# A change to a kernel

A Trainium2 kernel in raw Bass for eight cores. Each change is traced through the code before it is run; then its result is given, and at the end why.

## The inputs

From the reference program:

~~~python
kernel_name = 'mk_seq_preln_d1_jaxref_2048_b43df5'
~~~

The reference program's inputs, by name, type and shape, before any split over the cores:

~~~text
L0_attn_x: float32 [4, 4096, 2048]
L0_attn_Wq: float32 [2048, 2048]
L0_attn_bq: float32 [2048]
L0_attn_Wk: float32 [2048, 2048]
L0_attn_bk: float32 [2048]
L0_attn_Wv: float32 [2048, 2048]
L0_attn_bv: float32 [2048]
L0_attn_Wo: float32 [2048, 2048]
L0_attn_bo: float32 [2048]
L0_ffn_w_gate: float32 [8192, 2048]
L0_ffn_w_up: float32 [8192, 2048]
L0_ffn_w_down: float32 [2048, 8192]
~~~

## The kernel

This version passes the check below. Parts that the changes do not touch are left out, as marked.

~~~python
import numpy as np
from contextlib import ExitStack
import concourse.bass as bass
import concourse.mybir as mybir
from concourse.bass_utils import run_bass_kernel_spmd
F32 = mybir.dt.float32
BF16 = mybir.dt.bfloat16
FP8 = mybir.dt.float8e4
I32 = mybir.dt.int32
AF = mybir.ActivationFunctionType
ALU = mybir.AluOpType
AX = mybir.AxisListType
D = 2048
S = 4096
NH = 16
DH = 128
DF = 8192
OWN = 2048
NIC = D // 128
NW_OWN = OWN // 512
NW_KV = S // 512
NKB = S // 128
TWO_PI = 2.0 * np.pi
CH = float(np.round(TWO_PI * 2 ** 11) * 2.0 ** -11)
CM = float(np.round((TWO_PI - CH) * 2 ** 25) * 2.0 ** -25)
CL = float(np.round((TWO_PI - CH - CM) * 2 ** 39) * 2.0 ** -39)
CR = float(np.float32(TWO_PI - CH - CM - CL))
IH = float(np.float32(1.0 / TWO_PI))
IL = float(np.float32(1.0 / TWO_PI - IH))
PH = float(np.float32(np.pi / 2))
PM2 = float(np.float32(np.pi / 2 - PH))
PL2 = float(np.float32(np.pi / 2 - PH - PM2))
PIM = float(np.nextafter(np.float32(np.pi), np.float32(0.0)))
MAGIC = float(3 * 2 ** 51)
RND = float(3 * 2 ** 22)
SCALE = float(np.float32(1.0 / np.sqrt(128.0)))
class _RInst:
    __slots__ = ("incs",)
    def __init__(self):
        self.incs = []
    def then_inc(self, sem, val=1):
        self.incs.append((sem, val))
        return self
class Rec:
    FUSE = ("tensor_tensor", "tensor_scalar", "scalar_tensor_tensor", "tensor_copy",
            "tensor_reduce", "reciprocal", "memset", "activation")
    def __init__(self, name):
        self.name = name
        self.ops = []
        self.seen = {}
    def _op(self, meth, *a, **k):
        inst = _RInst()
        self.ops.append((meth, a, k, inst))
        return inst
    def __getattr__(self, meth):
        if meth.startswith("_") or meth in ("name", "ops", "seen", "replay"):
            raise AttributeError(meth)
        return lambda *a, **k: self._op(meth, *a, **k)
# ... lines 59 to 78 left out
    def __init__(self, h, name):
        self.h = h
        self.name = name
        self.v = 0
    def inc(self, inst, n=1):
        inst.then_inc(self.h, n)
        self.v += n
        return self.v
def build_program(upto=99):
    nc = bass.Bass("TRN2", target_bir_lowering=False)
    d_xkv = nc.dram_tensor("xkv", [S, D], F32, kind="ExternalInput")
    d_WqT = nc.dram_tensor("WqT", [D, D], F32, kind="ExternalInput")
    d_WkT = nc.dram_tensor("WkT", [D, D], F32, kind="ExternalInput")
    d_WvT = nc.dram_tensor("WvT", [D, D], F32, kind="ExternalInput")
    d_WoT = nc.dram_tensor("WoT", [D, D], F32, kind="ExternalInput")
    d_bqT = nc.dram_tensor("bqT", [128, NH], F32, kind="ExternalInput")
    d_bkT = nc.dram_tensor("bkT", [128, NH], F32, kind="ExternalInput")
    d_bqS = nc.dram_tensor("bqS", [128, NH], F32, kind="ExternalInput")
    d_bkS = nc.dram_tensor("bkS", [128, NH], F32, kind="ExternalInput")
    d_bvb = nc.dram_tensor("bvb", [128, D], F32, kind="ExternalInput")
    d_bob = nc.dram_tensor("bob", [128, D], F32, kind="ExternalInput")
    d_wgT = nc.dram_tensor("wgT", [D, DF], F32, kind="ExternalInput")
    d_wuT = nc.dram_tensor("wuT", [D, DF], F32, kind="ExternalInput")
    d_wdT = nc.dram_tensor("wdT", [DF, D], F32, kind="ExternalInput")
    d_qpos = nc.dram_tensor("qpos", [1, OWN], F32, kind="ExternalInput")
    d_pos = nc.dram_tensor("pos", [1, NKB + 128], F32, kind="ExternalInput")
    d_kpos = nc.dram_tensor("kpos", [128, NKB], F32, kind="ExternalInput")
    d_jcol = nc.dram_tensor("jcol", [128, 1], F32, kind="ExternalInput")
    d_sgn = nc.dram_tensor("sgn", [128, 1], F32, kind="ExternalInput")
    d_ident = nc.dram_tensor("ident", [128, 128], F32, kind="ExternalInput")
    d_out = nc.dram_tensor("out", [OWN, D], F32, kind="ExternalOutput")
    d_xlnkv = nc.dram_tensor("xlnkv", [S, D], BF16)
    d_qT = nc.dram_tensor("qTd", [D, OWN], BF16)
    d_kT = nc.dram_tensor("kTd", [D, S], BF16)
    d_v = nc.dram_tensor("vd", [NH, 128, NKB, 128], BF16)
    d_x1 = nc.dram_tensor("x1d", [OWN, D], F32)
    d_xint = nc.dram_tensor("xintd", [OWN, D], BF16)
    d_h = nc.dram_tensor("hd", [NW_OWN, DF // 512, 128, 2048], F32)
    d_wdt = nc.dram_tensor("wdtd", [4, 8, 128, 4096], FP8)
    Y = Rec("sync")
    T = Rec("tensor")
    V = Rec("vector")
    Sc = Rec("scalar")
    G = Rec("gpsimd")
    RECS = [Y, T, V, Sc, G]
    st = ExitStack()
    sems = []
    def mksem(name):
        s = Sem(st.enter_context(nc.semaphore(name)), name)
        sems.append(s)
        return s
    sT = mksem("sT")
    sV = mksem("sV")
    sS = mksem("sS")
    sG = mksem("sG")
    dm = {n: mksem("d_" + n) for n in
          ["misc", "x0", "x1", "xt0", "xt1", "w0", "st0", "st1", "q0", "q1",
           "kv0", "kv1", "c0", "c1", "h0", "h1", "o0", "o1", "p0", "p1",
           "g0", "g1", "u0", "u1", "dd0", "dd1", "wr0", "wr1", "wr2", "tn0",
           "tn1", "wa0", "wa1", "wb0", "wb1", "gx0", "gx1", "gs0", "gs1", "gi",
           "W0", "W1", "W2", "xl0", "xl1", "xl2", "ls0", "ls1", "bv", "bv1", "vs0", "vs1",
           "r0", "r1", "r2"] + [f"t{w}" for w in range(8)]}
    def wait(rec, *toks):
        for sem, val in toks:
            if val > rec.seen.get(sem.name, 0):
                rec.seen[sem.name] = val
                rec.wait_ge(sem.h, val)
    def barrier_all():
        for r in RECS:
            wait(r, *[(s, s.v) for s in sems])
    sb = lambda name, shape, dt: st.enter_context(nc.sbuf_tensor(name, shape, dt))
    g_ones_row = sb("g_ones_row", [1, 128], F32)
    g_ones_col = sb("g_ones_col", [128, 1], F32)
    g_ident = sb("g_ident", [128, 128], BF16)
    g_sxinv = sb("g_sxinv", [128, NW_OWN * 4], F32)
    g_rec127 = sb("g_rec127", [128, 1], F32)
    g_hamax = sb("g_hamax", [128, NW_OWN * 4], F32)
    wstats = {}
    for mi in range(3):
        wstats[mi] = (sb(f"p4a_swn{mi}", [128, 1], F32),
                      sb(f"p4a_tau{mi}", [128, 1], F32),
                      sb(f"p4a_ntau{mi}", [128, 1], F32))
    pA = st.enter_context(ExitStack())
    sbA = lambda name, shape, dt: pA.enter_context(nc.sbuf_tensor(name, shape, dt))
# ... lines 163 to 166 left out
    sb01 = lambda name, shape, dt: p01.enter_context(nc.sbuf_tensor(name, shape, dt))
# ... lines 168 to 179 left out
    big = [st.enter_context(nc.psum_tensor(f"big{i}", [128, 1024], F32)) for i in range(2)]
    pb = [big[i // 2][:, (i % 2) * 512:(i % 2 + 1) * 512] for i in range(4)]
    pb += [st.enter_context(nc.psum_tensor(f"pb{i}", [128, 512], F32))[:] for i in (4, 5)]
    prel = [(sT, 0)] * 8
    def vop(meth, *a, **k):
        wait(V, (sV, sV.v))
        return sV.inc(getattr(V, meth)(*a, **k))
    def sop(meth, *a, **k):
        wait(Sc, (sS, sS.v))
        return sS.inc(getattr(Sc, meth)(*a, **k))
    def gop(meth, *a, **k):
        wait(G, (sG, sG.v))
        return sG.inc(getattr(G, meth)(*a, **k))
    def top(meth, *a, **k):
        return sT.inc(getattr(T, meth)(*a, **k))
    gop("memset", g_ones_row[:], 1.0)
    gop("memset", g_ones_col[:], 1.0)
    gop("memset", g_onesb[:], 1.0)
    gop("memset", g_sel[:], 0.0)
    gop("memset", g_sel[:, 15:16], 1.0)
    gop("memset", g_Bd[:], 0.0)
    gop("memset", g_c10k[:], 10000.0)
    gop("memset", g_c127[:], 127.0)
    gop("memset", g_sxinv[:], 0.0)
    memtok = (sG, sG.v)
    with ExitStack() as p1:
        sb1 = lambda name, shape, dt: p1.enter_context(nc.sbuf_tensor(name, shape, dt))
        banks = pb + [p1.enter_context(nc.psum_tensor(f"p1b{i}", [128, 512], F32))[:]
                      for i in (6, 7)]
        xT = [sb1(f"p1_xT{w}", [128, NIC * 512], BF16) for w in range(NW_KV)]
        W0f, W1f, W2f = [sb1(f"p1_W{i}", [128, 4096], F32) for i in range(3)]
        R1 = sb1("p1_R1", [128, 6144], F32)
        bvt = sb1("p1_bv", [128, 512], F32)
        vo = [sb1(f"p1_vo{i}", [128, 512], BF16) for i in range(2)]
        lnS = sb1("p1_lnS", [128, 3 * 32], F32)
        wcol = sb1("p1_wcol", [128, 64], F32)
        wtot = sb1("p1_wtot", [128, 6], F32)
        wa_tot = sb1("p1_watot", [1, 1], F32)
        wat = [R1[:, 4096 + i * 1024:5120 + i * 1024] for i in range(2)]
        posr = W0f[0:1, 1792:1952]
        qposr = vo[0][0:1, 0:256].bitcast(F32)
        xsem = [dm["xl0"], dm["xl1"], dm["xl2"]]
        x7 = xT[7][:].bitcast(F32)
        xb = [R1[:, 0:2048], R1[:, 2048:4096], x7[:, 0:2048]]
        lnb = [R1[:, 4096:5120].bitcast(BF16), x7[:, 2048:3072].bitcast(BF16)]
        NEARLY = 24
        xslot = [b % 3 if b < NEARLY else b % 2 for b in range(NKB)]
        lslot = [b % 2 if b < NEARLY else 0 for b in range(NKB)]
        def x_load(b):
            xsem[xslot[b]].inc(Sc.dma_start(xb[xslot[b]], d_xkv.ap()[b * 128:(b + 1) * 128, :]),
                               16)
        def x_load_after(b):
            later = [c for c in range(b + 1, NKB) if xslot[c] == xslot[b]]
            if later:
                x_load(later[0])
        for b in range(3):
            x_load(b)
        for ap_d, t_s in [(d_jcol, g_jcol), (d_sgn, g_sgn), (d_bqT, g_bqT), (d_bkT, g_bkT),
                          (d_bqS, g_bqS), (d_bkS, g_bkS), (d_kpos, g_kpos)]:
            dm["misc"].inc(Y.dma_start(t_s[:], ap_d.ap()), 16)
        dm["misc"].inc(Y.dma_start(qposr, d_qpos.ap()[0:1, 0:128]), 16)
        bvsem = {0: dm["bv"], 1: dm["bv1"]}
        bvbuf = {0: R1[:, 5120:5632], 1: R1[:, 5632:6144], 2: bvt[:], 3: bvt[:]}
        def bv_load(g, *frees):
            wait(Y, *frees)
            bvsem[g % 2].inc(Y.dma_start(bvbuf[g], d_bvb.ap()[:, g * 512:(g + 1) * 512]), 16)
            return (bvsem[g % 2], bvsem[g % 2].v)
        bvtok = {g: bv_load(g) for g in range(2)}
        bvtok[2] = bv_load(2)
        misctok = (dm["misc"], dm["misc"].v)
        wld = [dm["W0"], dm["W1"], dm["W2"]]
        wtok = {}
        KQ = [(k, g) for k in ("k", "q") for g in range(8)]
        WV = [W0f, W1f, W2f, W1f]
        WSRC = {"v": d_WvT, "k": d_WkT, "q": d_WqT}
        wbuf = {("v", g): WV[g][:].bitcast(BF16) for g in range(4)}
        wsm = {("v", g): wld[(0, 1, 2, 1)[g]] for g in range(4)}
        for j, u in enumerate(KQ):
            o = ((j + 1) % 2) * 2048
            wbuf[u] = W0f[:, o:o + 2048].bitcast(BF16)
            wsm[u] = (wld[0], wld[2])[j % 2]
        def W_load(u, *frees):
            wait(G, *frees)
            cw = 512 if u[0] == "v" else 256
            for part in range(4):
                src = WSRC[u[0]].ap()[part * 512:(part + 1) * 512,
                                      u[1] * cw:(u[1] + 1) * cw].rearrange(
                    "(c p) o -> p c o", p=128)
                dst = wbuf[u][:, part * 4 * cw:(part + 1) * 4 * cw].rearrange(
                    "p (c o) -> p c o", c=4)
                wsm[u].inc(G.dma_start(dst, src), 16)
            wtok[u] = (wsm[u], wsm[u].v)
        W_load(("v", 0))
        W_load(("v", 1))
        dm["w0"].inc(G.dma_start(g_ident[:], d_ident.ap()), 16)
        identtok = (dm["w0"], dm["w0"].v)
        W_load(("v", 2))
        wait(V, memtok)
        vop("reciprocal", g_c127[:], g_c127[:])
        wait(T, (sV, sV.v), memtok)
        top("matmul", banks[7][:, 0:1], g_ones_row[:], g_c127[:], start=True, stop=True)
        wait(T, misctok)
        top("matmul", banks[6][:, 0:128], g_ones_row[:], qposr, start=True, stop=True)
        wait(V, (sT, sT.v), misctok)
        vop("tensor_copy", g_rec127[:], banks[7][:, 0:1])
        vop("tensor_scalar", g_mask2[:, 0:128], banks[6][:, 0:128], g_kpos[:, 0:1], None,
            ALU.is_ge)
        vop("tensor_scalar", g_mask2[:, 128:256], banks[6][:, 0:128], g_kpos[:, 4:5], None,
            ALU.is_ge)
        bankfree = {i: (sV, sV.v) for i in range(8)}
        lsem = [dm["ls0"], dm["ls1"]]
        lfree = [None, None]
        lntok = {}
        def ln_stats(b):
            sl = xslot[b]
            st3 = lnS[:, (b % 3) * 32:(b % 3 + 1) * 32]
            wait(V, (xsem[sl], xsem[sl].v))
            for i in range(4):
                sV.inc(V.bn_stats(st3[:, i * 6:(i + 1) * 6], xb[sl][:, i * 512:(i + 1) * 512]))
            vop("bn_aggr", st3[:, 24:26], st3[:, 0:24])
            vop("tensor_scalar", st3[:, 26:27], st3[:, 25:26], 1e-5, None, ALU.add)
            wait(Sc, (sV, sV.v))
            sop("activation", st3[:, 27:28], st3[:, 26:27], AF.Ln)
            sop("activation", st3[:, 28:29], st3[:, 27:28], AF.Exp, bias=0.0, scale=-0.5)
            return (sS, sS.v)
        def ln_norm(b, rtok):
            sl = xslot[b]
            so = lslot[b]
            st3 = lnS[:, (b % 3) * 32:(b % 3 + 1) * 32]
            wait(V, rtok)
            vop("scalar_tensor_tensor", st3[:, 29:30], st3[:, 24:25], -1.0, st3[:, 28:29],
                ALU.mult, ALU.mult)
            wait(Sc, (sV, sV.v))
            if lfree[so]:
                wait(Sc, lfree[so])
            sop("activation", lnb[so], xb[sl], AF.Identity, bias=st3[:, 29:30],
                scale=st3[:, 28:29])
            wait(Sc, (sS, sS.v))
            lsem[so].inc(Sc.dma_start(d_xlnkv.ap()[b * 128:(b + 1) * 128, :], lnb[so]), 16)
            lfree[so] = lntok[b] = (lsem[so], lsem[so].v)
            x_load_after(b)
        xttok = {}
        def xT_load(w):
            wait(Y, *[lntok[b] for b in range(4 * w, 4 * w + 4)])
            for ic in range(NIC):
                dm[f"t{w}"].inc(Y.dma_start(
                    xT[w][:, ic * 512:(ic + 1) * 512],
                    d_xlnkv.ap()[w * 512:(w + 1) * 512, ic * 128:(ic + 1) * 128],
                    transpose=True), 16)
            xttok[w] = (dm[f"t{w}"], dm[f"t{w}"].v)
        vsem = [dm["vs0"], dm["vs1"]]
        vfree = [None, None]
        nbank = [0]
        nvo = [0]
        vlast = {}
        def v_unit(b, g):
            w = b // 4
            bk = nbank[0] % 7
            nbank[0] += 1
            wb = wbuf[("v", g)]
            wait(T, wtok[("v", g)], xttok[w], bankfree[bk])
            for ic in range(NIC):
                m = T.matmul(banks[bk], xT[w][:, ic * 512 + (b % 4) * 128:
                                              ic * 512 + (b % 4 + 1) * 128],
                             wb[:, ic * 512:(ic + 1) * 512],
                             start=(ic == 0), stop=(ic == NIC - 1))
            sT.inc(m)
            vlast[g] = (sT, sT.v)
            e = nvo[0] % 2
            nvo[0] += 1
            wait(V, (sT, sT.v), bvtok[g])
            if vfree[e]:
                wait(V, vfree[e])
            sV.inc(V.tensor_tensor(vo[e][:], banks[bk], bvbuf[g], ALU.add))
            bankfree[bk] = (sV, sV.v)
            wait(Y, (sV, sV.v))
            vsem[e].inc(Y.dma_start(
                d_v.ap()[g * 4:(g + 1) * 4, :, b, :].rearrange("h p d -> p h d"),
                vo[e][:].rearrange("p (h d) -> p h d", h=4)), 16)
            vfree[e] = (vsem[e], vsem[e].v)
        VLAG = 8
        for b in range(NKB + VLAG):
            if b < NKB:
                rt = ln_stats(b)
            if b >= VLAG:
                for g in range(2):
                    v_unit(b - VLAG, g)
            if b < NKB:
                ln_norm(b, rt)
                if b % 4 == 3:
                    xT_load(b // 4)
        lnend = (sS, sS.v)
        W_load(("v", 3), vlast[1])
        W_load(("k", 0), vlast[0])
        items = []
        for mi, (wd, Rr, Cc) in enumerate([(d_wgT, D, DF), (d_wuT, D, DF), (d_wdT, DF, D)]):
            for ti in range(Rr // 128):
                for c in range(Cc // 1024):
                    items.append((mi, wd.ap()[ti * 128:(ti + 1) * 128, c * 1024:(c + 1) * 1024]))
        wsem = [dm["wb0"], dm["wb1"]]
        wfree = [(sV, sV.v)] * 2
        wi = [0]
        wpend = []
        def wa_load():
            k = wi[0]
            if k >= len(items):
                return
            wi[0] += 1
            sl = k % 2
            wait(Y, wfree[sl])
            wsem[sl].inc(Y.dma_start(wat[sl], items[k][1]), 16)
            wpend.append((k, (wsem[sl], wsem[sl].v)))
        def wa_reduce():
            if not wpend:
                return
            k, tok = wpend.pop(0)
            sl = k % 2
            j = k % 64
            if sl == 0:
                wait(V, tok, *([wcoltok[0]] if j == 0 and k else []))
                sV.inc(V.tensor_reduce(wcol[:, j // 2:j // 2 + 1], wat[sl], AX.X, ALU.add,
                                       apply_absolute_value=True))
                wfree[sl] = (sV, sV.v)
            else:
                wait(Sc, tok, *([wcoltok[0]] if j == 1 and k > 1 else []))
                sS.inc(Sc.activation(wat[sl], wat[sl], AF.Abs,
                                     accum_out=wcol[:, 32 + j // 2:33 + j // 2]))
                wfree[sl] = (sS, sS.v)
            if j == 63:
                wait(V, (sS, sS.v), (sV, sV.v))
                vop("tensor_reduce", wtot[:, k // 64:k // 64 + 1], wcol[:], AX.X, ALU.add)
                wcoltok[0] = (sV, sV.v)
            wa_load()
        wcoltok = [None]
        wa_n = [0]
        def wa_step():
            n = (wa_n[0] + 1) * 3 // 2 - wa_n[0] * 3 // 2
            wa_n[0] += 1
            for _ in range(n):
                wa_reduce()
        wa_load()
        wa_load()
        tt = [W0f[:, i * 320:(i + 1) * 320] for i in range(4)]
        tsm = W0f[:, 1280:1344]
        ttab = W0f[:, 1344:1664]
        tbase = W0f[:, 1664:1792]
        wait(Y, vlast[0])
        dm["misc"].inc(Y.dma_start(posr, d_pos.ap()), 16)
        postok = (dm["misc"], dm["misc"].v)
        hi, lo, w1, w2 = tt
        NT = NKB + 128
        def tables():
# ... lines 432 to 435 left out
            vop("tensor_scalar", tsm[0:1, 1:2], tsm[0:1, 0:1], -1.0 / 64.0, None, ALU.mult)
            bk = nbank[0] % 7
            nbank[0] += 1
            wait(T, (sV, sV.v), bankfree[bk], postok)
            top("matmul", banks[bk][:, 0:1], g_ones_row[:], tsm[0:1, 1:2], start=True, stop=True)
            top("matmul", banks[bk][:, 128:128 + NT], g_ones_row[:], posr, start=True,
# ... lines 442 to 484 left out
        def table_block(b, which):
            sinP, cosP = ttab[:, NKB:NT], ttab[:, NT + NKB:2 * NT]
            tab, c0 = (Ctab, 0) if which == 0 else (Stab, 64)
            out = tab[:, b * 128:(b + 1) * 128]
            vop("tensor_scalar", out, cosP, tbase[:, c0 + b:c0 + b + 1], None, ALU.mult)
            vop("scalar_tensor_tensor", out, sinP, tbase[:, c0 + 32 + b:c0 + 33 + b], out,
                ALU.mult, ALU.add)
# ... lines 492 to 544 left out
        def square():
            i, kind, h, w, nw, rtok, dtok = sqq.pop(0)
            e3 = i % 3
            wait(Sc, rtok, sqfree[e3])
            sS.inc(Sc.activation(sq[e3], ro[e3], AF.Square))
            rofree[e3] = [dtok, (sS, sS.v)]
            normq.append((i, kind, h, w, nw, (sS, sS.v)))
        def norm():
            i, kind, h, w, nw, stok = normq.pop(0)
            e3 = i % 3
            wait(T, stok)
            if w == 0:
                wait(T, pNfree[0])
            top("matmul", pN[0:16, :], g_sel[:, 15 - w:31 - w], sq[e3],
                start=(w == 0), stop=(w == nw - 1))
            sqfree[e3] = (sT, sT.v)
            if w == nw - 1:
                wait(V, (sT, sT.v))
                nm = nmk if kind == "k" else nmq
                vop("tensor_reduce", nm[0:16, h:h + 1], pN[0:16, :], AX.X, ALU.max)
                pNfree[0] = (sV, sV.v)
# ... lines 566 to 569 left out
        for gi, u in enumerate(KQ):
# ... lines 571 to 575 left out
            for hh in range(2):
                h = g * 2 + hh
                for w in range(nw):
                    xw = w if kind == "k" else 2 * w
                    bk = nbank[0] % 7
                    nbank[0] += 1
                    wait(T, wtok[u], bankfree[bk])
                    for ic in range(NIC):
                        m = T.matmul(banks[bk], wb[:, ic * 256 + hh * 128:
# ... lines 585 to 603 left out
            wlast[gi] = (sT, sT.v)
        while ropeq:
            rope_tail()
        while sqq:
            square()
        while normq:
            norm()
        while wpend:
            wa_reduce()
        for mi, (Rr, Cc) in enumerate([(D, DF), (D, DF), (DF, D)]):
            b_swn, b_tau, b_ntau = wstats[mi]
            wait(V, (sS, sS.v))
            vop("tensor_tensor", wtot[:, 2 * mi:2 * mi + 1], wtot[:, 2 * mi:2 * mi + 1],
                wtot[:, 2 * mi + 1:2 * mi + 2], ALU.add)
            wait(T, (sV, sV.v), bankfree[mi])
            top("matmul", banks[mi][0:1, 0:1], wtot[:, 2 * mi:2 * mi + 1], g_ones_col[:],
                start=True, stop=True)
            wait(V, (sT, sT.v))
            vop("tensor_scalar", wa_tot[:], banks[mi][0:1, 0:1], 1.0 / (Rr * Cc), 1e-5,
                ALU.mult, ALU.max)
            wait(T, (sV, sV.v))
            top("matmul", banks[mi][:, 0:1], g_ones_row[:], wa_tot[:], start=True, stop=True)
            wait(V, (sT, sT.v))
            vop("tensor_scalar", b_swn[:], banks[mi][:, 0:1], -1.0, None, ALU.mult)
            vop("tensor_scalar", b_tau[:], banks[mi][:, 0:1], 0.5, None, ALU.mult)
            vop("tensor_scalar", b_ntau[:], banks[mi][:, 0:1], -0.5, None, ALU.mult)
        identf = R1[:, 4096:4224]
        wait(V, identtok, *wfree)
        vop("tensor_copy", identf, g_ident[:])
        wait(T, (sV, sV.v), *[bankfree[b] for b in (3, 4)])
        for j, nm in enumerate((nmk, nmq)):
            sT.inc(T.transpose(banks[3 + j][:, 0:128], nm, identf))
            wait(V, (sT, sT.v))
            vop("tensor_reduce", g_nB[0:16, j:j + 1], banks[3 + j][0:16, 0:16], AX.X, ALU.max)
        wait(Sc, (sV, sV.v))
        sop("activation", g_nB[0:16, 0:2], g_nB[0:16, 0:2], AF.Ln)
        wait(V, (sS, sS.v))
        vop("tensor_tensor", g_nB[0:16, 2:3], g_nB[0:16, 0:1], g_nB[0:16, 1:2], ALU.add)
        wait(Sc, (sV, sV.v))
        sop("activation", g_nB[0:16, 3:4], g_nB[0:16, 2:3], AF.Exp, bias=0.0, scale=0.5)
        wait(V, (sS, sS.v))
        vop("tensor_scalar", g_Bd[0:16, :], g_ident[0:16, 0:16], g_nB[0:16, 3:4], -SCALE,
            ALU.mult, ALU.mult)
        wait(T, (sV, sV.v), bankfree[5])
        top("matmul", banks[5][:, 0:NH], ones128, g_Bd[:], start=True, stop=True)
        wait(V, (sT, sT.v))
# ... lines 650 to 654 left out
    NTB = OWN // 128
    with ExitStack() as p2:
        sb2 = lambda name, shape, dt: p2.enter_context(nc.sbuf_tensor(name, shape, dt))
        pb67 = [p2.enter_context(nc.psum_tensor(f"p2b{i}", [128, 512], F32)) for i in (6, 7)]
        psum_s, psum_o = pb67
        ctxp = [pb[4], pb[5]]
        Wosb = sb2("p2_Wo", [128, NIC * D], BF16)
        NKV = 3
        qTb = [sb2(f"p2_qT{i}", [128, 512], BF16) for i in range(NKV)]
        kTb = [sb2(f"p2_kT{i}", [128, S], BF16) for i in range(NKV)]
        vb = [sb2(f"p2_v{i}", [128, S], BF16) for i in range(NKV)]
        NEB = 4
        LAG = 3
        Eb = [sb2(f"p2_E{i}", [128, 1024], BF16) for i in range(NEB)]
        rinv = [sb2(f"p2_rinv{i}", [128, 512], F32) for i in range(2)]
        ctxT = [sb2(f"p2_ctxT{i}", [128, NH * 512], BF16) for i in range(2)]
        xres = [sb2(f"p2_xr{i}", [128, D], F32) for i in range(2)]
        x1b = [sb2(f"p2_x1{i}", [128, D], F32) for i in range(2)]
        xib = sb2("p2_xi", [128, D], BF16)
        bst = sb2("p2_bst", [128, 24], F32)
        bag = [sb2(f"p2_bag{i}", [128, 2], F32) for i in range(2)]
        rs = [sb2(f"p2_rs{i}", [128, 1], F32) for i in range(2)]
        cw = [sb2(f"p2_cw{i}", [128, 1], F32) for i in range(6)]
        g_bob = sb2("p2_bob", [128, D], F32)
        dm["misc"].inc(Y.dma_start(g_bob[:], d_bob.ap()), 16)
        bobtok = (dm["misc"], dm["misc"].v)
        wsem = dm["w0"]
        for part in range(4):
            rows = d_WoT.ap()[part * 512:(part + 1) * 512, :].rearrange(
                "(c p) o -> p c o", p=128)
            dst3 = Wosb[:, part * 4 * D:(part + 1) * 4 * D].rearrange(
                "p (c o) -> p c o", c=4)
            wsem.inc(G.dma_start(dst3, rows), 16)
# ... lines 688 to 691 left out
        def load_head(n):
            if n >= len(heads):
                return
            t, h = heads[n]
            sl = n % NKV
            if hfree[sl]:
                wait(Y, hfree[sl])
            W = 1024 * (t + 1)
            hsem[sl].inc(Y.dma_start(qTb[sl][:], d_qT.ap()[h * 128:(h + 1) * 128,
                                                           t * 512:(t + 1) * 512]), 16)
            hsem[sl].inc(Y.dma_start(kTb[sl][:, :W], d_kT.ap()[h * 128:(h + 1) * 128, :W]), 16)
            hsem[sl].inc(Y.dma_start(
                vb[sl][:, :W], d_v.ap()[h].rearrange("p k d -> p (k d)")[:, :W]), 16)
            htok.append((hsem[sl], hsem[sl].v))
        load_head(0)
        load_head(1)
        load_head(2)
        def pairs_of(t):
            diag = [(8 * t + j, 8 * t + 4 + j, j * 128) for j in range(4)]
            return diag + [(2 * i, 2 * i + 1, None) for i in range(4 * t)]
        scfree = [(sS, 0), (sS, 0)]
        Efree = [None] * NEB
        sumfree = [(sS, 0)]
        ctxfree = [(sV, 0), (sV, 0)]
        ctxTfree = [None, None]
        ctxdone = {}
# ... lines 718 to 726 left out
        def xr_load(tb):
# ... lines 728 to 734 left out
            def add_bo():
                wait(V, tok, bobtok)
                xrtok[tb] = (sV, vop("tensor_tensor", xres[sl][:], xres[sl][:], g_bob[:],
                                     ALU.add))
            return add_bo
        def ln2(tb):
# ... lines 741 to 745 left out
            def store_x1():
                wait(G, (sV, sV.v))
                x1sem[sl].inc(G.dma_start(d_x1.ap()[tb * 128:(tb + 1) * 128, :], x1[:]), 16)
            def stats(i):
                def f():
                    if i == 0:
                        store_x1()
                    vop("bn_stats", bst[:, i * 6:(i + 1) * 6], x1[:, i * 512:(i + 1) * 512])
                return f
            def aggr():
                vop("bn_aggr", bag[sl][:], bst[:])
                vop("tensor_scalar", rs[sl][:], var, 1e-5, None, ALU.add)
                wait(Sc, (sV, sV.v))
                sop("activation", rs[sl][:], rs[sl][:], AF.Ln)
                sop("activation", rs[sl][:], rs[sl][:], AF.Exp, bias=0.0, scale=-0.5)
            def fmax():
                vop("tensor_reduce", mx, x1[:], AX.X, ALU.max)
            def fmin():
                vop("tensor_reduce", mn, x1[:], AX.X, ALU.min)
            def cols():
                vop("tensor_tensor", a, mx, mean, ALU.subtract)
                vop("tensor_tensor", b, mean, mn, ALU.subtract)
                vop("tensor_tensor", a, a, b, ALU.max)
                wait(V, (sS, sS.v))
                vop("tensor_tensor", a, a, rs[sl][:], ALU.mult)
                vop("tensor_scalar", a, a, 1e-5, None, ALU.max)
                vop("tensor_scalar", g_sxinv[:, tb:tb + 1], a, g_rec127[:], None, ALU.mult)
                vop("reciprocal", b, g_sxinv[:, tb:tb + 1])
                vop("tensor_tensor", s6, rs[sl][:], b, ALU.mult)
                vop("tensor_tensor", s7, mean, s6, ALU.mult)
                vop("tensor_scalar", s7, s7, -1.0, None, ALU.mult)
            def scale():
                wait(V, (x1sem[sl], x1sem[sl].v))
                vop("tensor_scalar", x1[:], x1[:], s6, s7, ALU.mult, ALU.add)
            def rnd():
                wait(V, *xifree)
                vop("tensor_scalar", xib[:], x1[:], RND, -RND, ALU.add, ALU.add)
                x1free[sl] = [(sV, sV.v)]
                wait(G, (sV, sV.v))
                xisem.inc(G.dma_start(d_xint.ap()[tb * 128:(tb + 1) * 128, :], xib[:]), 16)
                xifree[:] = [(xisem, xisem.v)]
            return [stats(0), stats(1), stats(2), stats(3), aggr, fmax, fmin, cols, scale, rnd]
        def wo_group(w, g, bank):
            tbl, dmc = g // 4, g % 4
            tb = w * 4 + tbl
            def mm(c):
                def f():
                    if c == 0:
                        wait(T, (wsem, wsem.v), ctxdone[(w, NH - 1)])
                        if bank in wofree:
                            wait(T, wofree[bank])
                    m = T.matmul(WOB[bank],
                                 ctxT[w % 2][:, c * 512 + tbl * 128:c * 512 + (tbl + 1) * 128],
# ... lines 799 to 806 left out
            def evac():
                if tb not in xrtok:
                    pend.pop(tb)()
                wait(V, (sT, sT.v), xrtok[tb], *(x1free[tb % 2] if dmc == 0 else []))
                vop("tensor_tensor", x1b[tb % 2][:, dmc * 512:(dmc + 1) * 512], WOB[bank],
                    xres[tb % 2][:, dmc * 512:(dmc + 1) * 512], ALU.add)
# ... lines 813 to 820 left out
        WOB = {0: psum_o[:], 1: pb[0], 2: pb[1], 3: pb[2], 4: pb[3]}
# ... lines 822 to 830 left out
        def consume(g):
            n, t, h, i, np_, (ka, kb, c0) = steps[g]
            sl = n % NKV
            e = g % NEB
            cx = ctxp[n % 2]
            wait(T, done[g])
            if i == 0:
                wait(T, ctxfree[n % 2])
            for half, kk in enumerate((ka, kb)):
                lo = c0 or 0
                T.matmul(cx[:, lo:512], vb[sl][:, kk * 128:(kk + 1) * 128],
                         Eb[e][:, half * 512 + lo:(half + 1) * 512],
                         start=(i == 0 and half == 0), stop=(i == np_ - 1 and half == 1))
            if i == 0:
                wait(T, sumfree[0])
            for half in range(2):
                lo = c0 or 0
                m = T.matmul(psum_s[:, lo:512], g_onesb[:],
                             Eb[e][:, half * 512 + lo:(half + 1) * 512],
                             start=(i == 0 and half == 0), stop=(i == np_ - 1 and half == 1))
            sT.inc(m)
            Efree[e] = (sT, sT.v)
            if i == np_ - 1:
                hfree[sl] = (sT, sT.v)
                epi.append((n, t, h, (sT, sT.v)))
        def epilogue():
            n, t, h, tok = epi.pop(0)
            r = rinv[n % 2]
            wait(Sc, tok)
            wait(Sc, ctxfree[n % 2])
            sop("activation", r[:], psum_s[:], AF.Identity)
            sumfree[0] = (sS, sS.v)
            wait(V, (sS, sS.v))
            vop("reciprocal", r[:], r[:])
            if h == 0 and ctxTfree[t % 2]:
                wait(V, ctxTfree[t % 2])
            vop("tensor_tensor", ctxT[t % 2][:, h * 512:(h + 1) * 512], ctxp[n % 2], r[:],
                ALU.mult)
            ctxfree[n % 2] = ctxdone[(t, h)] = (sV, sV.v)
            load_head(n + NKV)
        for g in range(len(steps) + LAG):
            if g < len(steps):
# ... lines 873 to 895 left out
                dst = Eb[e][:].rearrange("p (b q) -> p b q", b=2)[:, :, lo:512]
                sop("activation", dst, src, AF.Exp, bias=g_negB[:, h:h + 1], scale=SCALE)
                scfree[g % 2] = (sS, sS.v)
                etok = (sS, sS.v)
                if c0 is not None:
# ... lines 901 to 904 left out
                    etok = (sV, sV.v)
                done.append(etok)
                for _ in range(fillrate):
                    if fillq:
                        fillq.pop(0)()
            if g >= LAG:
                consume(g - LAG)
            if epi:
                epilogue()
            if vq and (g >= len(steps) or steps[g][5][2] is None):
                vq.pop(0)()
        while vq:
            vq.pop(0)()
        wofree.update({b: scfree[0] for b in (1, 2)})
        wofree.update({b: scfree[1] for b in (3, 4)})
        for g in range(16):
            for f in wo_group(3, g, g % 5):
                f()
            if g % 4 == 3:
                while vq:
                    vq.pop(0)()
        barrier_all()
    pA.close()
    if upto == 4:
        return nc, st, RECS
    swn_g, tau_g, ntau_g = wstats[0]
    swn_u, tau_u, ntau_u = wstats[1]
    swn_d, tau_d, ntau_d = wstats[2]
    NFW = DF // 512
    NTOK = OWN // 128
    with ExitStack() as p4:
        sb4 = lambda name, shape, dt: p4.enter_context(nc.sbuf_tensor(name, shape, dt))
        pbx = pb + [p4.enter_context(nc.psum_tensor(f"p4b{i}", [128, 512], F32))
# ... lines 938 to 948 left out
        vop("tensor_scalar", colu[:], g_sxinv[:, :NTOK], swn_u[:], None, ALU.mult)
        def row_of(col, bank, frees):
            for b in range(4):
                d = diag[b % 2]
                vop("tensor_scalar", d[:], identf[:], col[:, b:b + 1], None, ALU.mult)
                wait(T, (sV, sV.v), (sG, sG.v), *(frees if b == 0 else []))
                top("matmul", pbx[bank][:, b * 128:(b + 1) * 128], ones128[:], d[:],
                    start=True, stop=True)
                wait(V, (sT, sT.v))
            return (sT, sT.v)
        with ExitStack() as p4f:
            sbf = lambda name, shape, dt: p4f.enter_context(nc.sbuf_tensor(name, shape, dt))
# ... lines 961 to 983 left out
            job = [0]
            def w_load(src, k):
                sl = k % 3
                if wlfree[sl]:
                    wait(Y, wlfree[sl])
                wlsem[sl].inc(Y.dma_start(wfb[sl][:].rearrange("p (c o) -> p c o", c=src.shape[1])
                                          if len(src.shape) == 3 else wfb[sl][:], src), 16)
                return (wlsem[sl], wlsem[sl].v)
            def tern_a(k, ltok, tau):
                wait(V, ltok, (sV, sV.v))
                vop("tensor_scalar", wpb[:], wfb[k % 3][:], tau[:], None, ALU.is_gt)
            def tern_b(k, out, ntau, free):
                if free:
                    wait(V, free)
                vop("scalar_tensor_tensor", out, wfb[k % 3][:], ntau[:], wpb[:],
                    ALU.is_lt, ALU.subtract, saturate=False)
                wlfree[k % 3] = (sV, sV.v)
# ... lines 1001 to 1017 left out
            def feed_load():
                if queue:
                    k = job[0]
                    job[0] += 1
                    j = queue.pop(0)
                    loaded.append((k, j, w_load(j[0], k)))
            stripefree = [None, None]
            def tern_first():
                k, (src, out, tau, ntau, ti), ltok = loaded[0]
                tern_a(k, ltok, tau)
# ... lines 1028 to 1060 left out
            def row_max():
                e, w, tok = late.pop(0)
                ha = hacc[:, w * 512:(w + 1) * 512]
                wait(V, tok, accfree[w])
                sV.inc(V.tensor_tensor(ha, ha, abb[e][:], ALU.max))
                abfree[e] = accfree[w] = (sV, sV.v)
            for fw in range(NFW):
# ... lines 1068 to 1072 left out
                for fs in range(4):
                    for w in range(NW_OWN):
                        i = n[0]
                        n[0] += 1
                        bg, bu = i % 4, 4 + i % 4
                        wait(T, xtok[w], sttok[fw], bankfree[bg])
                        for ic in range(NIC):
                            mm = T.matmul(pbx[bg][:],
# ... lines 1081 to 1084 left out
                        gtok = (sT, sT.inc(mm))
                        wait(T, bankfree[bu])
                        for ic in range(NIC):
                            mm = T.matmul(pbx[bu][:],
# ... lines 1089 to 1114 left out
                        hs.inc(Y.dma_start(d_h.ap()[w, fw, :, fs * 512:(fs + 1) * 512],
                                           h[:]), 16)
                        wait(Sc, htok, *(abfree[e:e + 1] if i > 1 else []))
                        sS.inc(Sc.activation(abb[e][:], h[:], AF.Abs))
                        hfree[i % 3] = [(hs, hs.v), (sS, sS.v)]
# ... lines 1120 to 1126 left out
        sbd = lambda name, shape, dt: p4.enter_context(nc.sbuf_tensor(name, shape, dt))
# ... lines 1128 to 1157 left out
        lsem = [dm["h0"], dm["h1"], dm["dd0"]]
        lfree = [None] * 3
        qtok = {}
        downdone = {}
        QG = [(w, g) for w in range(NW_OWN) for g in range(16)]
        ql = []
        def q_load(k):
            if k >= len(QG):
                return
            w, g = QG[k]
            sl = k % 3
            if lfree[sl]:
                wait(Y, lfree[sl])
            lsem[sl].inc(Y.dma_start(hst[sl][:], d_h.ap()[w, g]), 16)
            ql.append((lsem[sl], lsem[sl].v))
# ... lines 1173 to 1189 left out
        def wd_load(k):
            if k >= len(wq):
                return
            w, dmc, c = wq[k]
            sl = k % 3
            if wdfree2[sl]:
                wait(Y, wdfree2[sl])
            wdsem[sl].inc(Y.dma_start(wds[sl][:], d_wdt.ap()[dmc, c]), 16)
            wl.append((wdsem[sl], wdsem[sl].v))
# ... lines 1199 to 1264 left out
def _finalize(nc, st, RECS):
    with nc.Block() as block:
        block.sync(lambda e: RECS[0].replay(e))
        block.tensor(lambda e: RECS[1].replay(e))
        block.vector(lambda e: RECS[2].replay(e))
        block.scalar(lambda e: RECS[3].replay(e))
        block.gpsimd(lambda e: RECS[4].replay(e))
    st.close()
    return nc
def build(upto=99):
    nc, st, RECS = build_program(upto)
    return _finalize(nc, st, RECS)
def own_index(par):
    return np.concatenate([np.arange(128 * g, 128 * (g + 1)) for g in range(par, NKB, 2)])
def kv_index(par):
    blocks = []
    for t in range(NW_OWN):
        for q in (par, 1 - par):
            blocks += [8 * t + 2 * j + q for j in range(4)]
    return np.concatenate([np.arange(128 * g, 128 * (g + 1)) for g in blocks])
def host_inputs(inputs):
# ... lines 1286 to 1291 left out
    bk = np.asarray(inputs["L0_attn_bk"], np.float32)
    bv = np.asarray(inputs["L0_attn_bv"], np.float32)
# ... lines 1294 to 1297 left out
    half = np.concatenate([np.arange(0, 128, 2), np.arange(1, 128, 2)])
# ... lines 1299 to 1313 left out
    jcol = np.tile(np.arange(64, dtype=np.float32), 2).reshape(128, 1)
# ... lines 1315 to 1331 left out
def kernel(**inputs):
    in_maps = host_inputs(inputs)
    nc = build()
    res = run_bass_kernel_spmd(nc, in_maps, core_ids=list(range(8)))
    out = np.empty((4, S, D), np.float32)
    for c in range(8):
        b, par = c // 2, c % 2
        out[b, own_index(par)] = np.asarray(res.results[c]["out"])
    return out
~~~

## The check

Each version is built for the chip and then run in the instruction-level simulator with its race detector on. The run must end, and the outputs must be finite and agree with the reference within bounds. A version can fail by a data race, a semaphore race, a deadlock, NaN or inf, wrong values, a read of memory that it has not written, or a refusal by the build. The simulator fills memory that was never written with NaN and refuses most reads of bytes that still belong to an earlier tile.

## Change 1, to the kernel above

~~~diff
--- before.py
+++ after.py
@@ -202,6 +202,18 @@
     gop("memset", g_c127[:], 127.0)
     gop("memset", g_sxinv[:], 0.0)
     memtok = (sG, sG.v)
+    def mean_of(mi, col, bank, free, tot):
+        b_swn, b_tau, b_ntau = wstats[mi]
+        wait(T, (sV, sV.v), free)
+        top("matmul", bank[0:1, 0:1], col, g_ones_col[:], start=True, stop=True)
+        wait(V, (sT, sT.v))
+        vop("tensor_scalar", tot[:], bank[0:1, 0:1], 1.0 / (D * DF), 1e-5, ALU.mult, ALU.max)
+        wait(T, (sV, sV.v))
+        top("matmul", bank[:, 0:1], g_ones_row[:], tot[:], start=True, stop=True)
+        wait(V, (sT, sT.v))
+        vop("tensor_scalar", b_swn[:], bank[:, 0:1], -1.0, None, ALU.mult)
+        vop("tensor_scalar", b_tau[:], bank[:, 0:1], 0.5, None, ALU.mult)
+        vop("tensor_scalar", b_ntau[:], bank[:, 0:1], -0.5, None, ALU.mult)
     with ExitStack() as p1:
         sb1 = lambda name, shape, dt: p1.enter_context(nc.sbuf_tensor(name, shape, dt))
         banks = pb + [p1.enter_context(nc.psum_tensor(f"p1b{i}", [128, 512], F32))[:]
@@ -269,11 +281,10 @@
                     "p (c o) -> p c o", c=4)
                 wsm[u].inc(G.dma_start(dst, src), 16)
             wtok[u] = (wsm[u], wsm[u].v)
+        dm["w0"].inc(G.dma_start(g_ident[:], d_ident.ap()), 16)
+        identtok = (dm["w0"], dm["w0"].v)
         W_load(("v", 0))
         W_load(("v", 1))
-        dm["w0"].inc(G.dma_start(g_ident[:], d_ident.ap()), 16)
-        identtok = (dm["w0"], dm["w0"].v)
-        W_load(("v", 2))
         wait(V, memtok)
         vop("reciprocal", g_c127[:], g_c127[:])
         wait(T, (sV, sV.v), memtok)
@@ -287,9 +298,10 @@
         vop("tensor_scalar", g_mask2[:, 128:256], banks[6][:, 0:128], g_kpos[:, 4:5], None,
             ALU.is_ge)
         bankfree = {i: (sV, sV.v) for i in range(8)}
-        lsem = [dm["ls0"], dm["ls1"]]
         lfree = [None, None]
         lntok = {}
+        tbank = [banks[6].bitcast(BF16), banks[7].bitcast(BF16)]
+        tfree = [bankfree[6], bankfree[7]]
         def ln_stats(b):
             sl = xslot[b]
             st3 = lnS[:, (b % 3) * 32:(b % 3 + 1) * 32]
@@ -314,19 +326,36 @@
                 wait(Sc, lfree[so])
             sop("activation", lnb[so], xb[sl], AF.Identity, bias=st3[:, 29:30],
                 scale=st3[:, 28:29])
-            wait(Sc, (sS, sS.v))
-            lsem[so].inc(Sc.dma_start(d_xlnkv.ap()[b * 128:(b + 1) * 128, :], lnb[so]), 16)
-            lfree[so] = lntok[b] = (lsem[so], lsem[so].v)
+            lntok[b] = (sS, sS.v)
+            wait(Sc, lntok[b])
             x_load_after(b)
         xttok = {}
-        def xT_load(w):
-            wait(Y, *[lntok[b] for b in range(4 * w, 4 * w + 4)])
-            for ic in range(NIC):
-                dm[f"t{w}"].inc(Y.dma_start(
-                    xT[w][:, ic * 512:(ic + 1) * 512],
-                    d_xlnkv.ap()[w * 512:(w + 1) * 512, ic * 128:(ic + 1) * 128],
-                    transpose=True), 16)
-            xttok[w] = (dm[f"t{w}"], dm[f"t{w}"].v)
+        def turn(b):
+            so = lslot[b]
+            x3 = xT[b // 4][:].rearrange("p (c t) -> p c t", c=NIC)
+            toks = []
+            wait(T, lntok[b], identtok)
+            for half in range(2):
+                wait(T, tfree[half])
+                for j in range(8):
+                    m = T.transpose(tbank[half][:, j * 128:(j + 1) * 128],
+                                    lnb[so][:, (half * 8 + j) * 128:(half * 8 + j + 1) * 128],
+                                    g_ident[:])
+                sT.inc(m)
+                dst = x3[:, half * 8:half * 8 + 8, (b % 4) * 128:(b % 4 + 1) * 128]
+                src = tbank[half].rearrange("p (c t) -> p c t", c=8)
+                if half == 0:
+                    wait(Sc, (sT, sT.v), *x7free[b // 4])
+                    sS.inc(Sc.activation(dst, src, AF.Identity))
+                    toks.append((sS, sS.v))
+                else:
+                    wait(V, (sT, sT.v), *x7free[b // 4])
+                    sV.inc(V.tensor_copy(dst, src))
+                    toks.append((sV, sV.v))
+                tfree[half] = toks[-1]
+            lfree[so] = (sT, sT.v)
+            xttok[b] = toks
+        x7free = {w: [] for w in range(NW_KV)}
         vsem = [dm["vs0"], dm["vs1"]]
         vfree = [None, None]
         nbank = [0]
@@ -334,10 +363,10 @@
         vlast = {}
         def v_unit(b, g):
             w = b // 4
-            bk = nbank[0] % 7
+            bk = nbank[0] % (6 if g < 2 else 7)
             nbank[0] += 1
             wb = wbuf[("v", g)]
-            wait(T, wtok[("v", g)], xttok[w], bankfree[bk])
+            wait(T, wtok[("v", g)], *xttok[b], bankfree[bk])
             for ic in range(NIC):
                 m = T.matmul(banks[bk], xT[w][:, ic * 512 + (b % 4) * 128:
                                               ic * 512 + (b % 4 + 1) * 128],
@@ -357,22 +386,25 @@
                 d_v.ap()[g * 4:(g + 1) * 4, :, b, :].rearrange("h p d -> p h d"),
                 vo[e][:].rearrange("p (h d) -> p h d", h=4)), 16)
             vfree[e] = (vsem[e], vsem[e].v)
-        VLAG = 8
-        for b in range(NKB + VLAG):
+        for b in range(NKB + 2):
             if b < NKB:
                 rt = ln_stats(b)
-            if b >= VLAG:
+                ln_norm(b, rt)
+                if b == NKB - 5:
+                    x7free[7] = [(sS, sS.v), (sV, sV.v)]
+            if 1 <= b <= NKB:
+                turn(b - 1)
+            if b >= 2:
                 for g in range(2):
-                    v_unit(b - VLAG, g)
-            if b < NKB:
-                ln_norm(b, rt)
-                if b % 4 == 3:
-                    xT_load(b // 4)
+                    v_unit(b - 2, g)
+            if b == 10:
+                W_load(("v", 2), (sT, sT.v))
+        bankfree[6], bankfree[7] = tfree
         lnend = (sS, sS.v)
         W_load(("v", 3), vlast[1])
         W_load(("k", 0), vlast[0])
         items = []
-        for mi, (wd, Rr, Cc) in enumerate([(d_wgT, D, DF), (d_wuT, D, DF), (d_wdT, DF, D)]):
+        for mi, (wd, Rr, Cc) in enumerate([(d_wgT, D, DF), (d_wuT, D, DF)]):
             for ti in range(Rr // 128):
                 for c in range(Cc // 1024):
                     items.append((mi, wd.ap()[ti * 128:(ti + 1) * 128, c * 1024:(c + 1) * 1024]))
@@ -411,12 +443,8 @@
                 wcoltok[0] = (sV, sV.v)
             wa_load()
         wcoltok = [None]
-        wa_n = [0]
         def wa_step():
-            n = (wa_n[0] + 1) * 3 // 2 - wa_n[0] * 3 // 2
-            wa_n[0] += 1
-            for _ in range(n):
-                wa_reduce()
+            wa_reduce()
         wa_load()
         wa_load()
         tt = [W0f[:, i * 320:(i + 1) * 320] for i in range(4)]
@@ -610,23 +638,11 @@
             norm()
         while wpend:
             wa_reduce()
-        for mi, (Rr, Cc) in enumerate([(D, DF), (D, DF), (DF, D)]):
-            b_swn, b_tau, b_ntau = wstats[mi]
-            wait(V, (sS, sS.v))
+        wait(V, (sS, sS.v))
+        for mi in range(2):
             vop("tensor_tensor", wtot[:, 2 * mi:2 * mi + 1], wtot[:, 2 * mi:2 * mi + 1],
                 wtot[:, 2 * mi + 1:2 * mi + 2], ALU.add)
-            wait(T, (sV, sV.v), bankfree[mi])
-            top("matmul", banks[mi][0:1, 0:1], wtot[:, 2 * mi:2 * mi + 1], g_ones_col[:],
-                start=True, stop=True)
-            wait(V, (sT, sT.v))
-            vop("tensor_scalar", wa_tot[:], banks[mi][0:1, 0:1], 1.0 / (Rr * Cc), 1e-5,
-                ALU.mult, ALU.max)
-            wait(T, (sV, sV.v))
-            top("matmul", banks[mi][:, 0:1], g_ones_row[:], wa_tot[:], start=True, stop=True)
-            wait(V, (sT, sT.v))
-            vop("tensor_scalar", b_swn[:], banks[mi][:, 0:1], -1.0, None, ALU.mult)
-            vop("tensor_scalar", b_tau[:], banks[mi][:, 0:1], 0.5, None, ALU.mult)
-            vop("tensor_scalar", b_ntau[:], banks[mi][:, 0:1], -0.5, None, ALU.mult)
+            mean_of(mi, wtot[:, 2 * mi:2 * mi + 1], banks[mi], bankfree[mi], wa_tot)
         identf = R1[:, 4096:4224]
         wait(V, identtok, *wfree)
         vop("tensor_copy", identf, g_ident[:])
@@ -666,7 +682,7 @@
         NEB = 4
         LAG = 3
         Eb = [sb2(f"p2_E{i}", [128, 1024], BF16) for i in range(NEB)]
-        rinv = [sb2(f"p2_rinv{i}", [128, 512], F32) for i in range(2)]
+        rinv = sb2("p2_rinv", [128, 512], F32)
         ctxT = [sb2(f"p2_ctxT{i}", [128, NH * 512], BF16) for i in range(2)]
         xres = [sb2(f"p2_xr{i}", [128, D], F32) for i in range(2)]
         x1b = [sb2(f"p2_x1{i}", [128, D], F32) for i in range(2)]
@@ -678,6 +694,40 @@
         g_bob = sb2("p2_bob", [128, D], F32)
         dm["misc"].inc(Y.dma_start(g_bob[:], d_bob.ap()), 16)
         bobtok = (dm["misc"], dm["misc"].v)
+        WP = 512
+        wat = [sb2(f"p2_wa{i}", [128, WP], F32) for i in range(2)]
+        wcol = sb2("p2_wcol", [128, 32], F32)
+        wtot = sb2("p2_wtot", [128, DF * D // (128 * WP * 32)], F32)
+        wsum = sb2("p2_wsum", [128, 1], F32)
+        wone = sb2("p2_wone", [1, 1], F32)
+        wasem = [dm["wb0"], dm["wb1"]]
+        wafree = [None, None]
+        waq = [(ti, c) for ti in range(DF // 128) for c in range(D // WP)]
+        wapend = []
+        wan = [0]
+        def wa_load():
+            if waq:
+                ti, c = waq.pop(0)
+                sl = wan[0] % 2
+                if wafree[sl]:
+                    wait(Y, wafree[sl])
+                wasem[sl].inc(Y.dma_start(wat[sl][:], d_wdT.ap()[ti * 128:(ti + 1) * 128,
+                                                                 c * WP:(c + 1) * WP]), 16)
+                wapend.append((wan[0], (wasem[sl], wasem[sl].v)))
+                wan[0] += 1
+        def wa_reduce():
+            if wapend:
+                k, tok = wapend.pop(0)
+                wait(V, tok)
+                j = k % 32
+                if j == 0:
+                    wait(V, (sV, sV.v))
+                sV.inc(V.tensor_reduce(wcol[:, j:j + 1], wat[k % 2][:], AX.X, ALU.add,
+                                       apply_absolute_value=True))
+                wafree[k % 2] = (sV, sV.v)
+                if j == 31:
+                    vop("tensor_reduce", wtot[:, k // 32:k // 32 + 1], wcol[:], AX.X, ALU.add)
+                wa_load()
         wsem = dm["w0"]
         for part in range(4):
             rows = d_WoT.ap()[part * 512:(part + 1) * 512, :].rearrange(
@@ -706,6 +756,8 @@
         load_head(0)
         load_head(1)
         load_head(2)
+        wa_load()
+        wa_load()
         def pairs_of(t):
             diag = [(8 * t + j, 8 * t + 4 + j, j * 128) for j in range(4)]
             return diag + [(2 * i, 2 * i + 1, None) for i in range(4 * t)]
@@ -855,9 +907,9 @@
                 epi.append((n, t, h, (sT, sT.v)))
         def epilogue():
             n, t, h, tok = epi.pop(0)
-            r = rinv[n % 2]
+            r = rinv
             wait(Sc, tok)
-            wait(Sc, ctxfree[n % 2])
+            wait(Sc, ctxfree[(n + 1) % 2])
             sop("activation", r[:], psum_s[:], AF.Identity)
             sumfree[0] = (sS, sS.v)
             wait(V, (sS, sS.v))
@@ -911,10 +963,16 @@
                 consume(g - LAG)
             if epi:
                 epilogue()
+            if g * 2 // 5 != (g + 1) * 2 // 5:
+                wa_reduce()
             if vq and (g >= len(steps) or steps[g][5][2] is None):
                 vq.pop(0)()
         while vq:
             vq.pop(0)()
+        while wapend:
+            wa_reduce()
+        vop("tensor_reduce", wsum[:], wtot[:], AX.X, ALU.add)
+        mean_of(2, wsum[:], psum_s, sumfree[0], wone)
         wofree.update({b: scfree[0] for b in (1, 2)})
         wofree.update({b: scfree[1] for b in (3, 4)})
         for g in range(16):
~~~

### Trace

1. The hunks, in order.
 - `mean_of` is new: two matmuls into column 0 of a bank, `wstats[mi]` written, sT and sV incremented.
 - The `g_ident` DMA moves ahead of the V weights, and `W_load(("v", 2))` is removed there.
 - `lsem` is gone; `tbank` and `tfree` cover banks 6 and 7 as BF16 [128, 1024].
 - `ln_norm`: the store to `d_xlnkv` is gone and `lntok[b]` is now an sS token.
 - `xT_load` becomes `turn(b)`: 16 PE transposes, a ScalarE copy and a VectorE copy into `xT[b // 4]`; `lfree` becomes an sT token.
 - `v_unit`: banks modulo 6 for g < 2, and a wait on `xttok[b]`.
 - The main loop is `range(NKB + 2)`: stats(b), norm(b), turn(b-1), v_unit(b-2). `x7free[7]` is set at b = 27, and W2f is loaded at b = 10.
 - `items` loses wdT, `wa_step` is one reduce, and the final means go through `mean_of`.
 - Phase 2: a single `rinv`; new `wat`, `wcol`, `wtot`, `wsum`, `wone`; 256 wdT pieces reduced during attention; then `mean_of(2, ...)` on `psum_s`.

2. `mean_of` and its operands. The first matmul gives one value, VectorE scales it into `tot`, and the second broadcasts it. T waits `(sV, sV.v)` before each, and V waits `(sT, sT.v)`. `wstats` is allocated before `mean_of` is called. 1/(D*DF) equals the old 1/(Rr*Cc) for all three matrices. For `psum_s` the last ScalarE read is covered by `sumfree[0]`. The order is closed.

3. The identity and the transposes. `g_ident` is written by the gpsimd DMA, and `wait(T, lntok[b], identtok)` precedes its first read. `identtok` is (w0, 16), and w0 has no other increment before that. Each half writes 8 x 128 BF16 columns, 2048 bytes, exactly one bank. Input and output are both BF16; the Trainium skill says transposes write the input dtype uncast. The output runs are unit step, of even length and 4-byte aligned, so that page's pairing rule leaves every element at its address.

4. Banks 6 and 7. `tfree` starts as `bankfree[6]` and `bankfree[7]`, the sV tokens after the mask reads. For b = 0, half 0 goes to bank 6 and is read by ScalarE; half 1 goes to bank 7 and is read by VectorE. `tfree[half] = toks[-1]` is awaited before the next write to that bank. `v_unit` with modulo 6 uses banks 0 to 5 only. After the loop `bankfree[6], bankfree[7] = tfree` hands them on. No bank conflict appears here.

5. The `xb` slots. For b = 0, 1, 2 the loads are issued ahead. `ln_norm(b)` waits its own sS token, and before that sV, so `x_load_after(b)` refills `xb[sl]` only after both engines have read it. The change of slot at b = 24 uses slots 0 and 1, loaded after blocks 21 and 22. This holds.

6. The `lnb` slots on the first trips. `ln_norm(b)` waits `lfree[so]`, set by `turn` of the slot's previous holder. For b = 0 and 1 the slots are 0 and 1 with no token. At b = 2 the slot is 0; its holder was block 0, and `turn(0)` was recorded in iteration 1, so `lfree[0]` covers its transposes. At b = 3, slot 1, `turn(1)` was recorded in iteration 2. The alternation carries the order because `turn` lags the norm by one block.

7. What happens when the alternation ends? The unchanged line is `lslot = [b % 2 if b < NEARLY else 0 for b in range(NKB)]` with `NEARLY = 24`.
 - Iteration 24: `ln_norm(24)` uses slot 0 and waits `lfree[0]` from `turn(22)`, recorded in iteration 23. `turn(23)` then reads slot 1.
 - Iteration 25: `ln_norm(25)` also uses slot 0. `lfree[0]` is still the token of `turn(22)`, since `turn(24)` comes later in this same iteration. ScalarE writes `lnb[0]` with block 25.
 - Only then is `turn(24)` recorded; its transposes read `lnb[0]` for block 24.

8. Does another wait order those two accesses?
 - ScalarE before the write waits sV for the statistics of block 25 and `lfree[0]`. Its last sT wait is the evacuation in `turn(23)`, before the transposes of block 24.
 - VectorE in iteration 25 has waited sT only for `turn(23)` and `v_unit(22)`.
 - T before the reads waits `lntok[24]`, an sS value below that of `ln_norm(25)`, and `tfree` tokens from `turn(23)`. None reaches the norm of block 25.

 Hence the ScalarE write of `R1[:, 4096:5120]` and the TensorE reads of the same bytes are unordered both ways. If the write lands first, block 24 is transposed from block 25's rows. The same pairing recurs for blocks 25 to 30.

9. `x7free`. `lnb[1]` and `xb[2]` lie in `xT[7]`. Their last users are block 23's norm and `turn(23)` in iteration 24. `turn(28)` writes `xT[7]` after waiting the tokens taken at b = 27 and its own sT value. That neighbouring hazard is guarded.

10. After the loop. `wat` covers `lnb[0]`; `wfree` is an sV token after VectorE's copy in `turn(31)`, which waited on the last transposes. `W_load(("v", 2), (sT, sT.v))` at b = 10 precedes its first use with g = 2. The wg and wu items are 2 x 16 x 8 = 256, filling four `wtot` columns.

11. Phase 2. `waq` has 64 x 4 = 256 pieces, giving 8 `wtot` columns; 8192*2048/(128*512*32) = 8. `wcol` is protected by the j = 0 wait, and the fold at j = 31 by `vop`. With one `rinv`, `ctxfree[(n + 1) % 2]` is the previous head's multiply, its last reader.

12. Space in phase 2. Bytes per partition: Wo 65536, q/k/v 52224, E 8192, rinv 2048, ctxT 32768, xr and x1 32768, xi 4096, bob 8192, wat 4096, small ones about 312, printed globals about 940, together 211172 of about 212,800. The pA tensors in the omitted lines are not all known, so this total cannot be finished; growth is about 2.2 KiB. It stays a minor risk of refusal.

13. Weighing. The unordered reuse of `lnb[0]` from block 25 on is present on every schedule, because no semaphore path joins the two accesses. Wrong values would be its consequence, but the race detector meets the race first. The forecast is a data race.

Verdict before the run: it fails with a data race (chance of passing: 4 in 100).

### Result

The version failed with a semaphore race.

~~~text
SemaphoreRace: DVE (I-28995) waits for semaphore $152 d_bv >= 16, which can be met by SP (I-54) (incremented it to 16) and also by SP (I-56) (incremented it to 32): on hardware the wait may pass after either.
~~~

## Trying a fix

DVE waits `bvtok[0]`, d_bv >= 16, in the first `v_unit`. SP I-54, the load for g = 0, brings d_bv to 16; SP I-56, `bv_load(2)`, brings it to 32, because `bvsem[g % 2]` gives both one semaphore and nothing separates them. Issue on one queue does not order the increments of these two DMAs. Removing `xT_load` set this off: its SP transposes, queued later and awaited before `v_unit`, are likely what ordered I-56 before the wait. The repair must order I-56 after the increment counted by the wait, so the g = 2 load waits for `bvtok[0]`; g = 1 has d_bv1 alone here. Steps 7 and 8 also found a separate real fault: `ln_norm(b)` overwrites `lnb[0]` before `turn(b - 1)` sets `lfree[0]` from b = 25. Recording `turn` first supplies that token.

~~~diff
--- before.py
+++ after.py
@@ -258,5 +258,5 @@
             return (bvsem[g % 2], bvsem[g % 2].v)
         bvtok = {g: bv_load(g) for g in range(2)}
-        bvtok[2] = bv_load(2)
+        bvtok[2] = bv_load(2, bvtok[0])
         misctok = (dm["misc"], dm["misc"].v)
         wld = [dm["W0"], dm["W1"], dm["W2"]]
@@ -390,9 +390,10 @@
             if b < NKB:
                 rt = ln_stats(b)
+            if 1 <= b <= NKB:
+                turn(b - 1)
+            if b < NKB:
                 ln_norm(b, rt)
                 if b == NKB - 5:
                     x7free[7] = [(sS, sS.v), (sV, sV.v)]
-            if 1 <= b <= NKB:
-                turn(b - 1)
             if b >= 2:
                 for g in range(2):
~~~

SP now issues the g = 2 bias load only after d_bv reaches 16, so 32 cannot stand in for the counted increment. Each norm waits for the transposes of the previous holder of its `lnb` slot, also when only slot 0 remains. `x7free[7]` is still set at b = 27 and first used at b = 29. No count or buffer size changes, and no wait points forward. The remaining risk is an ordering in left-out lines that leaned on the removed SP transposes. Chance of passing: 77 in 100.

The patched version passed the check.

The run confirms that both edits together pass; it was not made on a chip, and neither was tested alone. The patch cures the shared count, since SP issues the g = 2 load only after the first has landed, giving up the overlap of those two. The try's "must" is stricter than the rule: ordering the g = 2 load after the wait for d_bv >= 16, or giving it a semaphore of its own, would also remove the race. `turn(b - 1)` before `ln_norm(b)` is needed from b = 25; up to b = 24 it adds more order than needed, since it puts the norm after that block's copies. That the removed SP transposes gave the earlier order rests partly on left-out lines.

## Why change 1 failed

The rule that decides the case: an increment that a wait did not count is safe when it is ordered after the wait, or after the increments that the wait counted. Before the change, `v_unit` waited on `xttok[w]`, the count of SP transposes queued behind the bias loads, and the checker likely took that completion as following both. In the changed version I-56 is ordered after neither the wait nor I-54. The Trainium skill's page on DMA says that completion is not FIFO per issuing engine, and that engine completions of a later DMA can fill the count of two loads in flight on one semaphore. A chip could thus read stale bytes in `bvbuf[0]`.

The trace in hindsight. No step visited `bvsem = {0: dm["bv"], 1: dm["bv1"]}` or the `bvtok[g]` wait in `v_unit`. Step 1 noted that `xT_load` becomes `turn(b)`, but no step listed what its DMA wait had ordered.

Step 13's forecast of a data race named the wrong kind of failure. Its claim "the race detector meets the race first" weighed the `lnb` race only against wrong values: the bias wait is needed at b = 2, the `lnb` reuse only at b = 25.

The fault of steps 7 and 8 looks real on the printed lines, though no run reported it. The patched version does not have it: `turn(b - 1)` is recorded between `ln_stats(b)` and `ln_norm(b)`, so at b = 25 `lfree[0]` already covers the transposes of block 24.

To carry over. When a change removes a DMA and the wait on its completion, check every semaphore shared by earlier DMAs issued without waits from the same queue: a wait for the lower count may have been ordered only through the removed one. An increment that such a wait does not count is then safe when it is ordered after the wait or after the increments that it counts, or when it goes to another semaphore.
